# A change to a kernel

A Trainium2 kernel in raw Bass. Each change is traced through the code before it is run; then its result is given, and at the end why.

## The kernel

This version passes the check below. Parts that the changes do not touch are left out, as marked.

~~~python
from contextlib import ExitStack
import concourse.bass as bass
from concourse import mybir
F32 = mybir.dt.float32
U32 = mybir.dt.uint32
I32 = mybir.dt.int32
ALU = mybir.AluOpType
ACT = mybir.ActivationFunctionType
AX = mybir.AxisListType.X
P = 128
BATCH, LEN, D = 2, 2048, 256
TOK = BATCH * LEN
NT = TOK // P
KC = D // P
NB = 8
NS, DTR = 16, 32
NX = DTR + 2 * NS
E, H = 8, 512
HC = H // P
ROWW = D + 1
FT = (2 * TOK) // P + E - 1
FTP = FT + 1
CH = 512
NCH = TOK // CH
CPB = LEN // CH
TPC = CH // P
DG = 32
G = D // DG
NH = 4
RING = 4
UNITS = NCH * G
REST = UNITS + 2
SINGLE = 3
LAG = 3
SHARED = (3, 4, 6, 7)
SCAN_UNITS = {3: (0, 1), 6: (2, 3)}
XR, XT, YE = 6, 4, 3
CONST_LOADS, CONST2_LOADS = 5, 8
GRP = 8
NGRP = 2 * NT // GRP
HOT = 3
LN_SPLIT = dict(rows_v=(0, 2), rows_a=(2, 6), rows_p=(6, 8))
EARLY = 2
EPS_LN, EPS_NORM = 1e-5, 1e-12
BIG = 3.0e38
def program(nc, x_in, means_in, prompt_in, xproj_in, dtw_in, dtb_in, alog_in, ds_in, gate_in, w1_in, w3_in, w2_in, out):
    with ExitStack() as ctx:
        def sb(name, shape, dt=F32):
            return ctx.enter_context(nc.sbuf_tensor(name, shape, dt))
        def sem(name):
            return ctx.enter_context(nc.semaphore(name))
        def dram(name, shape):
            return nc.dram_tensor(name, shape, F32, kind="Internal").ap()
# ... lines 54 to 56 left out
        dd_d = dram("dd_d", [NCH * D, 2 * CH])
        ring = sb("ring", [P, RING, NH, CH])
        bc = sb("bc", [P, 2, 2, NH, CH])
        late = sb("late", [P, 2 * 2 * CH + 2 * TPC * D])
        dd = late[:, 0:2048].rearrange("p (s r c) -> p s r c", s=2, r=2)
        w1 = sb("w1", [P, E * KC * H])
        w3 = sb("w3", [P, E * KC * H])
        oh_b = [w3[:, h * GRP * 2 * FTP:(h + 1) * GRP * 2 * FTP].rearrange("p (t a j) -> p t a j", t=GRP, a=2)
                for h in range(HOT)]
        oh_a = [w3[:, 3456 + h * GRP * P:3456 + (h + 1) * GRP * P].rearrange("p (t j) -> p t j", t=GRP) for h in range(HOT)]
        spare = w3[:, 6528:7040]
        backwards = w3[:, 7040:7040 + FTP]
        iota128 = spare[:, 0:P]
        low = spare[:, 128:192]
        high = spare[:, 192:256]
        whole = spare[:, 256:320].bitcast(I32)
        posf2 = spare[:, 320:384]
        prf = spare[:, 384:448].rearrange("p (a t) -> p a t", a=2)
        idp1 = spare[:, 448:480]
        padid = spare[:, 480:481]
        w2x = sb("w2x", [P, NT * ROWW])
        w2 = w2x[:, 0:E * HC * D]
        row = w2x[:, :].rearrange("p (t c) -> p t c", c=ROWW)
        row_u = row.bitcast(U32)
        ya = [late[:, at:at + TPC * D].rearrange("p (t c) -> p t c", t=TPC) for at in (2048, 3072)]
        ids = sb("ids", [P, NT], U32)
        state = sb("state", [P, G * NH])
        aneg = sb("aneg", [P, G * NH])
        ident = sb("ident", [P, P])
        fold = sb("fold", [P, DG])
        skip = sb("skip", [P, D])
        dcol = sb("dcol", [P, KC])
        y1 = sb("y1", [P, P])
        tab = sb("tab", [P, FTP, 2])
        etab = sb("etab", [1, FTP], I32)
        need = sb("need", [1, FT - UNITS - 2], I32)
        pool = sb("pool", [P, 5128])
        xr = [pool[:, at:at + D] for at in (0, 256, 3072, 3328, 4352, 4608)]
        xt = [pool[:, at:at + D] for at in (512, 768, 3584, 3840)]
        sg = pool[:, 1024:2048].rearrange("p (s c) -> p s c", s=2)
        ht = pool[:, 2048:2560]
        ye = [pool[:, at:at + D] for at in (2560, 2816, 4096)]
        ye_last = bc[:, 0, 1, :, :].rearrange("p n c -> p (n c)")
        flat = ring[:, :, :, :].rearrange("p a b c -> p (a b c)")
        def prep_buffers(v, el1, osort):
            return dict(xsr=v[:, 0:TPC * (D + 1)].rearrange("p (t c) -> p t c", c=D + 1),
                        xd=v[:, 2056:2056 + CH // 2], el=[v[:, 2568:3080], el1],
                        dd=[v[:, 3080 + 1024 * h:4104 + 1024 * h].rearrange("p (k c) -> p k c", k=2) for h in range(KC)],
                        osort=osort)
        osort = [sb("osort0", [NB, CH])[:, :], sb("osort1", [NB, CH])[:, :]]
        prep = [prep_buffers(pool, late[:, 3072:3584], osort[0]),
                prep_buffers(flat, flat[:, 5128:5640], osort[1])]
        ut = [v.rearrange("p (k c) -> p k c", k=KC) for v in (pool[:, 1032:2056], flat[:, 6144:7168], flat[:, 1032:2056])]
        over = late[0:NB, 3584:4096]
        iota512 = sb("iota512", [NB, CH])
        xprojT = sb("xprojT", [P, KC, NX])
# ... lines 113 to 118 left out
        xin = ring[:, :, :, :].rearrange("p a b c -> p (a b c)").rearrange("p (t c) -> p t c", c=D)
        tmp = bc[:, :, :, :, :].rearrange("p a b c d -> p (a b c d)")
        room = [[tmp, 0, 2 * 2 * NH * CH], [late, 0, 4096]]
        def cut(n, parts=P):
            r = room[0] if room[0][1] + n <= room[0][2] else room[1]
            a = r[1]
            r[1] += n
            assert r[1] <= r[2]
            return r[0][0:parts, a:a + n]
# ... lines 128 to 168 left out
        etf = cut(FTP, 1)
        over_e = cut(FT - UNITS - 2, 1)
        need_f = cut(FT - UNITS - 2, 1)
        lo2 = cut(BATCH * NB, NB).rearrange("p (b k) -> p b k", b=BATCH)
        lo1 = cut(BATCH, NB)
# ... lines 174 to 180 left out
        pnat = cut(D, NS)
        xpnat = cut(D, NX)
        dtnat = cut(KC * DTR).rearrange("p (k r) -> p k r", k=KC)
        mT = cut(KC * NB).rearrange("p (k r) -> p k r", k=KC)
        pT = cut(KC * NS).rearrange("p (k r) -> p k r", k=KC)
        def ps(name, cols):
            return ctx.enter_context(nc.psum_tensor(name, [P, cols], F32))
        pb = ps("pb", 1024)
        fa = [ps("fa0", 512), ps("fa1", 512)]
        fb = [ps("fb0", 512), ps("fb1", 512)]
        pd = fb[1]
        pt = ps("pt", 512)
        py = ps("py", 512)
        pz = py
        rows_ps = [(fa[0][:, :], fb[0][:, :]), (pb[:, 0:512], pb[:, 512:1024])]
        x_ps = [fa[1][:, 0:CH // 2], fa[1][:, CH // 2:CH]]
        inv = py[:, 0:2 * FTP].rearrange("p (a j) -> p a j", a=2)
        delta_ps = [fb[1], pt]
        names = """passed x_in0 x_in1 const_in const2_in pad_ready xn_put w1_in w_in0 w_in1 w_in2 w_in3 w_in4 w_in5 w_in6 w_in7 w_landed ln_stats ln_var ln_sd rows_v rows_a rows_p
        ln_tr ln_ev ln_mm ln_lgt ln_back skip_ready acc_put pool_const dve_const small_tr small_cp cp_ready norm_sq
        norm_sqrt norm_ready sqrt_v sqrt_done chain masks_ready ranks_ready gap_ready exp_gap probs_ready pos_ready
        ffn_pos_ready pool_step xs_put0 xs_put1 oh_a_done oh_e_done oh_b_done oh_p_done inv_step etab_ready tab_ready aneg_exp xs_in0 xs_in1 pr_tr pr_ut pr_os pr_x
        pr_xd pr_dp0 pr_dp1 pr_dh0 pr_dh1 pr_ab pr_ex pr_ln pr_de pr_du bc_put0 bc_put1 dd_put00 dd_put01 dd_put10
        dd_put11 pr_ids pr_re bc_in dd_in0 dd_in1 exp_done du_put dbu_done scan_done low_kept h_ready hd_done hc_done sum_done state_cleared y1_done
        ytr_done ya_done hc_last xr_in0 xr_in1 xr_in2 xr_in3 xr_in4 xr_in5 xtr_done xt_done a_done b_done gate_done silu_done
        htr_done ht_done w2_done ye_done added""".split()
        S = {n: sem(n) for n in names}
        x_sem = [S["x_in0"], S["x_in1"]]
        dd_in = [S["dd_in0"], S["dd_in1"]]
        xr_in = [S[f"xr_in{k}"] for k in range(XR)]
        block = ctx.enter_context(nc.Block())
        def apart(eng):
            eng.sem_inc(S["passed"], 1)
        def shared(u):
            return u % G in SHARED and u != UNITS - 1
        def shares_by(u):
            return sum(shared(v) for v in range(u + 1))
        def rows_ready(eng, tiles):
            i, local = divmod(tiles - 1, 2 * TPC)
            for name, (a, b) in LN_SPLIT.items():
                count = (b - a) * i + min(max(local + 1 - a, 0), b - a)
                if count:
                    eng.wait_ge(S[name], count)
        def x_turned(j):
            return py if j == 0 else pt if j <= REST else pb
        def experts_by(u):
            return max(0, u)
        LAST_SCANS = UNITS
        FREE = LAST_SCANS + 1
        def scans_by(u):
            c, g = u // G, u % G
            return 0 if c == 0 else (c - 1) * TPC + sum(len(SCAN_UNITS[k]) for k in SCAN_UNITS if k <= g)
        def unit_of_expert(j):
            return min(j + 1, UNITS - 1)
        def weighed(j):
            return ye[j % YE] if j < FREE else ye_last[:, D * (j - FREE):D * (j - FREE) + D]
        def landed_expert(j):
            return 16 * (1 + j + 1 + scans_by(unit_of_expert(j)) + (TPC if j > LAST_SCANS else 0))
        def landed_scan(c, n):
            u = (c + 1) * G + next(k for k in SCAN_UNITS if n in SCAN_UNITS[k])
            return 16 * (1 + experts_by(u - 1) + c * TPC + n + 1)
        @block.sync
        def _(sp):
# ... lines 244 to 246 left out
            with sp.Fori(1, NCH // 2) as i:
                for h in range(2):
                    sp.wait_ge(x_sem[h], 16 * i)
                    apart(sp)
                    sp.dma_start(xin[:, bass.ds(8 * i + 4 * h, TPC), :],
                                 x_v[bass.ds(2 * i + h, 1), :, :, :].rearrange("o p j d -> (o p) j d")).then_inc(x_sem[h], 16)
            def load_up(e, w, src):
                sp.dma_start(w[:, e * KC * H:(e + 1) * KC * H].rearrange("p (k h) -> p k h", k=KC),
                             src[E - 1 - e].rearrange("(k p) h -> p k h", p=P)).then_inc(S["w1_in" if w is w1 else f"w_in{e}"], 16)
            acc_v = out[0:TOK, :].rearrange("(q j p) d -> q p j d", p=P, j=TPC)
            for q in range(NCH):
# ... lines 258 to 268 left out
            def load_sorted(c):
                sp.wait_ge(S[f"xs_put{c // CPB}"], 16 * NT // BATCH)
                if c >= 2:
                    sp.wait_ge(S["pr_tr"], c - 1)
                    sp.wait_ge(S["pr_ids"], c - 1)
                sp.dma_start(prep[c % 2]["xsr"], xs_v[c]).then_inc(S[f"xs_in{c % 2}"], 16)
            def store_dd(c):
                for h in range(KC):
                    sp.wait_ge(S["pr_du"], KC * c + h + 1)
                    sp.dma_start(dd_d[D * c + P * h:D * c + P * h + P, :],
                                 prep[c % 2]["dd"][h].rearrange("p k c -> p (k c)")).then_inc(S[f"dd_put{c % 2}{h}"], 16)
            def store_bc(c):
                sp.wait_ge(S["pr_xd"], c + 1)
                for n in range(2):
                    sp.dma_start(bc_d[c][:, CH // 2 * n:CH // 2 * n + CH // 2],
                                 prep[c % 2]["xd"][NX * n + DTR:NX * n + NX, :]).then_inc(S[f"bc_put{c % 2}"], 16)
            def load_dd(u):
                if u >= 2:
                    sp.wait_ge(S["exp_done"], u - 1)
                    sp.wait_ge(S["du_put"], u - 1)
                for q in range(P // DG):
                    sp.dma_start(dd[DG * q:DG * q + DG, u % 2, :, :].rearrange("p k c -> p (k c)"),
                                 dd_d[u * DG:u * DG + DG, :]).then_inc(dd_in[u % 2], 16)
            def load_bc(c, q):
                for r in range(2):
                    n = r * NS + NH * q
                    src = bc_d[c:c + 1, n:n + NH, :].rearrange("o n c -> o (n c)").to_broadcast([DG, NH * CH])
                    sp.dma_start(bc[DG * q:DG * q + DG, c % 2, r, :, :], src).then_inc(S["bc_in"], 16)
            def load_down(e):
                sp.dma_start(w2[:, e * HC * D:(e + 1) * HC * D].rearrange("p (k d) -> p k d", k=HC),
                             w2_in[E - 1 - e].rearrange("(k p) d -> p k d", p=P)).then_inc(S[f"w_in{e}"], 16)
            def count_landed(e):
                sp.wait_ge(S[f"w_in{e}"], 32)
                sp.sem_inc(S["w_landed"], 1)
# ... lines 303 to 337 left out
                    load_dd(1)
                    count_landed(1)
            for u in range(UNITS):
                c, g = u // G, u % G
                if u >= 2:
                    load_dd(u)
                for e in {2: range(EARLY, 5), 3: range(5, E)}.get(u, ()):
                    load_up(e, w3, w3_in)
                    load_down(e)
                if u == 3:
                    for e in range(EARLY, E):
                        count_landed(e)
                if u == 3:
                    for n in range(KC * 2):
                        sp.wait_ge(S[f"dd_put{n // 2}{n % 2}"], 16 * NCH // 2)
                    for n in range(2):
                        sp.wait_ge(S[f"bc_put{n}"], 32 * NCH // 2)
                if g == 4 and c + 1 < NCH:
                    if c:
                        sp.wait_ge(S["hc_done"], G * c)
                        sp.wait_ge(S["hd_done"], len(SHARED) * c)
                    sp.wait_ge(S["bc_in"], 128 * (c + 1))
                if g >= 4 and c + 1 < NCH:
                    load_bc(c + 1, g - 4)
        @block.gpsimd
        def _(po):
            po.memset(ident[:, :], 0.0).then_inc(S["pool_step"], 1)
            po.memset(fold[:, :], 0.0).then_inc(S["pool_step"], 1)
            po.memset(tri, 1.0).then_inc(S["pool_step"], 1)
            po.wait_ge(S["pool_step"], 3)
            po.affine_select(out=ident[:, :], in_=ident[:, :], compare_op=ALU.not_equal, fill=1.0, base=0,
                             pattern=[[-1, P]], channel_multiplier=1).then_inc(S["pool_const"], 1)
            for q in range(P // DG):
                po.affine_select(out=fold[:, :], in_=fold[:, :], compare_op=ALU.not_equal, fill=1.0, base=-DG * q,
                                 pattern=[[-1, DG]], channel_multiplier=1).then_inc(S["pool_step"], 1)
                po.wait_ge(S["pool_step"], 4 + q)
            po.affine_select(out=tri, in_=tri, compare_op=ALU.is_gt, fill=0.0, base=0,
                             pattern=[[1, P]], channel_multiplier=-1).then_inc(S["pool_const"], 1)
            po.iota(row_u.bitcast(I32)[:, :, D:D + 1], [[P, NT], [0, 1]], base=0, channel_multiplier=1).then_inc(S["pool_const"], 1)
            po.iota(iota128, [[1, P]], base=0, channel_multiplier=0, allow_small_or_imprecise_dtypes=True).then_inc(S["pool_const"], 1)
            po.iota(backwards, [[-1, FTP]], base=FT - 1, channel_multiplier=0, allow_small_or_imprecise_dtypes=True).then_inc(S["pool_const"], 1)
            po.iota(idp1, [[P, NT]], base=1, channel_multiplier=1, allow_small_or_imprecise_dtypes=True).then_inc(S["pool_const"], 1)
            po.iota(padid, [[0, 1]], base=TOK + 1, channel_multiplier=1, allow_small_or_imprecise_dtypes=True).then_inc(S["pool_const"], 1)
            po.iota(km8, [[1, NB]], base=-NB, channel_multiplier=0, allow_small_or_imprecise_dtypes=True).then_inc(S["pool_const"], 1)
            po.iota(jt, [[-1, FTP]], base=FT - 1, channel_multiplier=0, allow_small_or_imprecise_dtypes=True).then_inc(S["pool_const"], 1)
            po.iota(c512, [[CH, NCH]], base=0, channel_multiplier=0, allow_small_or_imprecise_dtypes=True).then_inc(S["pool_const"], 1)
            po.iota(iota512[:, :], [[1, CH]], base=0, channel_multiplier=0, allow_small_or_imprecise_dtypes=True).then_inc(S["pool_const"], 1)
            def scatter(dst, index, t, done):
                po.indirect_dma_start(dst[:, :], bass.IndirectOffsetOnAxis(ap=index[:, t:t + 1], axis=0),
                                      row[:, t, 0:dst.shape[1]], None).then_inc(done, 16)
            for i in range(NCH // 2):
# ... lines 389 to 399 left out
            def gather(j):
                if j >= XR:
                    po.wait_ge(S["xtr_done"], j - XR + 1)
                po.indirect_dma_start(xr[j % XR], None, xn_d[:, :],
                                      bass.IndirectOffsetOnAxis(ap=tab.bitcast(U32)[:, j, 0:1], axis=0)).then_inc(xr_in[j % XR], 16)
            def add_expert(j, others=None):
                po.wait_ge(S["ye_done"], j + 2)
                if others is None:
                    po.wait_ge(S["added"], landed_expert(j) - 16)
                else:
                    po.wait_ge(S["added"], others)
                    apart(po)
                po.indirect_dma_start(out[:, :], bass.IndirectOffsetOnAxis(ap=tab.bitcast(U32)[:, j, 0:1], axis=0),
                                      weighed(j), None, compute_op=ALU.add).then_inc(S["added"], 16)
            def add_scan(c, n, after):
                po.wait_ge(S["ya_done"], G * (c + 1))
                po.wait_ge(S["added"], after)
                po.indirect_dma_start(out[:, :], bass.IndirectOffsetOnAxis(ap=ids[:, TPC * c + n:TPC * c + n + 1], axis=0),
                                      ya[c % 2][:, n, :], None, compute_op=ALU.add).then_inc(S["added"], 16)
            def multiply(u, states):
                r = ring[:, u % RING, states, :].rearrange("p n c -> p (n c)")
                return po.tensor_tensor(r, r, bc[:, u // G % 2, 1, states, :].rearrange("p n c -> p (n c)"), ALU.mult)
            po.wait_ge(S["xn_put"], 16 * (NCH + 1))
            po.wait_ge(S["pr_tr"], NCH - 1)
# ... lines 424 to 432 left out
            for u in range(UNITS):
# ... lines 434 to 445 left out
                elif split < NH // 2:
                    done = multiply(u, slice(split, NH // 2))
                done.then_inc(S["hc_done"], 1)
                if j >= 0:
                    add_expert(j)
# ... lines 451 to 457 left out
            for j in range(FREE + 1, FT):
                k = j - FREE - 1
                add_expert(j, po.value_load(need[0:1, k:k + 1], min_val=landed_expert(FREE) - 16, max_val=landed_expert(FT - 1)))
            po.wait_ge(S["added"], landed_expert(FT - 1))
        @block.scalar
        def _(ac):
# ... lines 464 to 485 left out
            ac.wait_ge(S["dve_const"], 1)
            ac.copy(cpT[:, DTR + NS:NX], py[0:NB, 0:NS]).then_inc(S["cp_ready"], 1)
            def deviation(i):
                ac.wait_ge(S["ln_var"], i + 1)
                ac.activation(sd, rt, ACT.Sqrt).then_inc(S["ln_sd"], 1)
            def normalize(i):
                ac.wait_ge(S["ln_stats"], i + 1)
                for t in range(2 * TPC * i + LN_SPLIT["rows_a"][0], 2 * TPC * i + LN_SPLIT["rows_a"][1]):
                    ac.activation(row[:, t, 0:D], xin[:, t, :], ACT.Identity, bias=shift[:, t:t + 1],
                                  scale=rstd[:, t:t + 1]).then_inc(S["rows_a"], 1)
# ... lines 496 to 517 left out
            def take_u(c):
                ac.wait_ge(S["pr_tr"], c + 1)
                if c >= 3:
                    ac.wait_ge(S["pr_x"], c - 2)
                    ac.wait_ge(S["pr_du"], KC * (c - 2))
                for k in range(KC):
                    ac.copy(ut[c % 3][:, k, :], rows_ps[c % 2][k]).then_inc(S["pr_ut"], 1)
            def take_x(c):
                xd = prep[c % 2]["xd"]
                ac.wait_ge(S["pr_x"], c + 1)
                if c >= 2:
                    ac.wait_ge(S[f"bc_put{c % 2}"], 32 * (c // 2))
                    for h in range(KC):
                        ac.wait_ge(S[f"pr_dp{h}"], c - 1)
                ac.copy(xd, x_ps[c % 2]).then_inc(S["pr_xd"], 1)
            def softplus_abs(c):
                for h in range(KC):
                    ac.wait_ge(S[f"pr_dp{h}"], c + 1)
                    if c >= 2:
                        ac.wait_ge(S["pr_de"], KC * (c - 2) + h + 1)
                    ac.activation(prep[c % 2]["el"][h], delta_ps[h][:, :], ACT.Abs, bias=dtb[:, h:h + 1]).then_inc(S["pr_ab"], 1)
            def softplus_exp(c):
                for h in range(KC):
                    e = prep[c % 2]["el"][h]
                    ac.wait_ge(S["pr_ab"], KC * c + h + 1)
                    ac.activation(e, e, ACT.Exp, scale=-1.0).then_inc(S["pr_ex"], 1)
            def softplus_ln(c):
                for h in range(KC):
                    e = prep[c % 2]["el"][h]
                    ac.wait_ge(S["pr_ex"], KC * c + h + 1)
                    ac.activation(e, e, ACT.Ln, bias=1.0).then_inc(S["pr_ln"], 1)
            def exps(u):
                ac.wait_ge(dd_in[u % 2], 64 * (u // 2 + 1))
                if u == 0:
                    ac.wait_ge(S["pr_tr"], NCH)
                    ac.wait_ge(S["pr_ids"], NCH)
                    ac.wait_ge(S["pr_du"], KC * (NCH - 2))
                elif u == 1:
                    ac.wait_ge(S["pr_du"], KC * NCH)
                    ac.wait_ge(S["bc_put1"], 32 * NCH // 2)
                    ac.wait_ge(S["dd_put10"], 16 * NCH // 2)
                elif u == 2:
                    ac.wait_ge(S["dd_put11"], 16 * NCH // 2)
                if u >= RING:
                    ac.wait_ge(S["sum_done"], u - RING + 1)
                g = u % G
                for n in range(NH):
                    ins = ac.activation(ring[:, u % RING, n, :], dd[:, u % 2, 0, :], ACT.Exp,
                                        scale=aneg[:, NH * g + n:NH * g + n + 1])
                ins.then_inc(S["exp_done"], 1)
            def put_du(u):
                if u:
                    ac.wait_ge(S["dbu_done"], 2 * u)
                else:
                    ac.wait_ge(dd_in[0], 64)
                    ac.wait_ge(S["pr_re"], KC * NCH)
                ac.copy(pd[:, :], dd[:, u % 2, 1, :]).then_inc(S["du_put"], 1)
            def take_y(u):
                c, g = u // G, u % G
                ac.wait_ge(S["ytr_done"], u + 1)
                if u + 1 < UNITS:
                    ac.wait_ge(S["sum_done"], u + 2)
                if g == 0 and c >= 2:
                    ac.wait_ge(S["added"], landed_scan(c - 2, TPC - 1))
                ac.copy(ya[c % 2][:, :, DG * g:DG * g + DG], pz[:, 384:512].rearrange("p (j d) -> p j d", j=TPC)).then_inc(S["ya_done"], 1)
            def take_sum(u):
                ac.wait_ge(S["sum_done"], u + 1)
                if u:
                    ac.wait_ge(S["ytr_done"], u)
                ac.copy(y1[:, :], pz[:, 256:384]).then_inc(S["y1_done"], 1)
            def evac_xt(j):
                ac.wait_ge(S["xtr_done"], j + 1)
                if j == 2:
                    ac.wait_ge(S["dd_put00"], 16 * NCH // 2)
                ac.copy(xt[j % XT], x_turned(j)[:, 0:D]).then_inc(S["xt_done"], 1)
            def weigh(g):
                ac.wait_ge(S["oh_b_done"], g + 1)
                for t in range(GRP):
                    at = GRP * g + t
                    ins = ac.activation(oh_b[g % HOT][:, t, 1, :], oh_b[g % HOT][:, t, 1, :], ACT.Copy,
                                        scale=prf[:, at // NT, at % NT:at % NT + 1])
                ins.then_inc(S["oh_p_done"], 1)
# ... lines 600 to 604 left out
            for c in range(NCH):
                if c + 1 < NCH:
                    take_u(c + 1)
                softplus_abs(c)
                softplus_exp(c)
                if c + 1 < NCH:
                    take_x(c + 1)
                else:
                    evac_xt(0)
                softplus_ln(c)
                if c == 0:
                    weigh(NGRP - 1)
            ac.wait_ge(S["aneg_exp"], 2)
            def gate(j):
                ac.wait_ge(S["a_done"], j + 1)
                if j >= 2:
                    ac.wait_ge(S["htr_done"], j - 1)
                ac.activation(sg[:, j % 2, :], fa[j % 2][:, :], ACT.Silu).then_inc(S["gate_done"], 1)
            def evac_ht(j):
                ac.wait_ge(S["htr_done"], j + 1)
                if j == 0:
                    ac.wait_ge(S["bc_put0"], 32 * NCH // 2)
                ac.copy(ht, pt[:, :]).then_inc(S["ht_done"], 1)
            def evac_y(j):
                ac.wait_ge(S["w2_done"], j + 1)
                if j >= FREE:
                    ac.wait_ge(S["hc_done"], G * (NCH - 1))
                    ac.wait_ge(S["hd_done"], len(SHARED) * (NCH - 1))
                elif j >= YE:
                    ac.wait_ge(S["added"], landed_expert(j - YE))
                elif j == 2:
                    ac.wait_ge(S["dd_put01"], 16 * NCH // 2)
                ac.activation(weighed(j), py[:, 0:D], ACT.Copy, scale=tab[:, j, 1:2]).then_inc(S["ye_done"], 1)
            ac.sem_inc(S["ye_done"], 1)
            put_du(0)
            exps(0)
            ac.preload_act_table_set("silu_and_others")
            gate(0)
            evac_xt(1)
            ac.preload_act_table_set("exp_and_others")
            exps(1)
            for j in range(1, FT):
                u = j
                first = j < SINGLE or j % 2
                if first:
                    ac.preload_act_table_set("silu_and_others")
                    if j > 1:
                        gate(j)
                if u < UNITS:
                    put_du(u)
                if j == 1:
                    gate(j)
                evac_ht(j - 1)
                if first:
                    if j >= SINGLE:
                        gate(j + 1)
                    if u + 1 < UNITS:
                        ac.preload_act_table_set("exp_and_others")
                if LAG < u <= UNITS + LAG:
                    take_y(u - LAG - 1)
                if LAG <= u < UNITS + LAG:
                    take_sum(u - LAG)
                ahead = j + 1 if j < SINGLE else j + 2
                if ahead < FT:
                    evac_xt(ahead)
                if u + 1 < UNITS:
                    exps(u + 1)
                evac_y(j - 1)
                if j == SINGLE - 1:
                    evac_xt(j + 2)
            evac_ht(FT - 1)
            evac_y(FT - 1)
        @block.vector
        def _(ve):
            chained = [0]
            def link(ins, base=0):
                chained[0] += 1
                ins.then_inc(S["chain"], 1)
                ve.wait_ge(S["chain"], base + chained[0])
            ve.memset(wg[:, :, 2 * NB:DG], 0.0)
            ve.memset(pad, 0.0).then_inc(S["pad_ready"], 1)
            ve.memset(ones, 1.0)
            ve.memset(state[:, :], 0.0)
            link(ve.memset(cpT[:, :], 0.0))
            ve.engine_nop().then_inc(S["dve_const"], 1)
            ve.wait_ge(S["const_in"], 16 * CONST_LOADS)
            ve.tensor_tensor_reduce(mjunk, mnat, mnat, 1.0, 0.0, ALU.mult, ALU.add, msum).then_inc(S["norm_sq"], 1)
            ve.wait_ge(S["norm_sqrt"], 1)
            link(ve.tensor_scalar(mrec, mrec, EPS_NORM, None, ALU.max))
            link(ve.reciprocal(mrec, mrec))
            ve.tensor_scalar(mnrm, mnat, mrec, None, ALU.mult).then_inc(S["norm_ready"], 1)
            before_ln = chained[0]
            LN_LINKS = 7
            with ve.Fori(0, NCH // 2) as i:
                base = i * LN_LINKS
                q8 = 2 * TPC * i
                for h in range(2):
                    ve.wait_ge(x_sem[h], 16 * (i + 1))
                    for t in range(TPC * h, TPC * h + TPC):
                        ins = ve.bn_stats(stats[:, t, :], xin[:, bass.ds(q8 + t, 1), :].rearrange("p o d -> p (o d)"))
                link(ins, base)
                apart(ve)
                for t in range(2 * TPC):
                    ins = ve.bn_aggr(mv[:, t, :], stats[:, t, :])
                link(ins, base)
                ve.tensor_copy(var[:, bass.ds(q8, 2 * TPC)], mv[:, :, 1])
                ve.tensor_copy(mean[:, bass.ds(q8, 2 * TPC)], mv[:, :, 0])
                ve.tensor_scalar(rt, mv[:, :, 1], EPS_LN, None, ALU.add).then_inc(S["ln_var"], 1)
                ve.wait_ge(S["ln_var"], i + 1)
                ve.wait_ge(S["ln_sd"], i + 1)
                link(ve.reciprocal(rs, sd), base)
                link(ve.tensor_tensor(sd, rs, rs, ALU.mult), base)
                link(ve.tensor_tensor(sd, sd, rt, ALU.mult), base)
                link(ve.tensor_scalar(sd, sd, -0.5, 1.5, ALU.mult, ALU.add), base)
                link(ve.tensor_tensor(rs, rs, sd, ALU.mult), base)
                ve.scalar_tensor_tensor(shift[:, bass.ds(q8, 2 * TPC)], mv[:, :, 0], -1.0, rs, ALU.mult, ALU.mult)
                ve.tensor_copy(rstd[:, bass.ds(q8, 2 * TPC)], rs).then_inc(S["ln_stats"], 1)
                for t in range(*LN_SPLIT["rows_v"]):
                    ve.tensor_scalar(row[:, bass.ds(q8 + t, 1), 0:D].rearrange("p o d -> p (o d)"),
                                     xin[:, bass.ds(q8 + t, 1), :].rearrange("p o d -> p (o d)"),
                                     mv[:, t, 0:1], rs[:, t:t + 1], ALU.subtract, ALU.mult).then_inc(S["rows_v"], 1)
            assert chained[0] - before_ln == LN_LINKS
# ... lines 727 to 734 left out
            def over_k(v):
                return v.rearrange("p (t o) -> p t o", o=1).to_broadcast([P, NT, NB])
            def over_t(v):
                return v.rearrange("p (o k) -> p o k", o=1).to_broadcast([P, NT, NB])
            def first_largest(src, top, onehot):
                link(ve.tensor_reduce(top, src, AX, ALU.max))
                link(ve.tensor_tensor(eq, src, over_k(top), ALU.is_equal))
                link(ve.tensor_tensor(eq, eq, over_t(km8), ALU.mult))
                link(ve.tensor_reduce(mn8, eq, AX, ALU.min))
                link(ve.tensor_tensor(onehot, over_t(km8), over_k(mn8), ALU.is_equal))
# ... lines 745 to 758 left out
            def tiles_last(v, kind):
                return v[:, 0:half].rearrange("p (b k i) -> p b k i", **by_i) if kind == 0 else \
                    v[:, half:2 * half].rearrange("p (k i) -> p k i", k=NB)
            def running_sum(a):
                link(ve.tensor_tensor_scan(cs[:, a:a + half], ones[:, 0:half], cn[:, a:a + half], 0.0, ALU.mult, ALU.add))
                link(ve.tensor_tensor(ex[:, a:a + half], cs[:, a:a + half], cn[:, a:a + half], ALU.subtract))
# ... lines 765 to 812 left out
            def cluster_rows(c):
                if c >= 2:
                    ve.wait_ge(S["pr_x"], c - 1)
                if c:
                    ve.wait_ge(S["pr_os"], c)
                osort = prep[c % 2]["osort"]
                link(ve.tensor_scalar(over, iota512[:, :], hi_c[:, c:c + 1], None, ALU.is_ge))
                ve.scalar_tensor_tensor(osort, iota512[:, :], lo_c[:, c:c + 1], over, ALU.is_ge, ALU.subtract).then_inc(S["pr_os"], 1)
# ... lines 821 to 838 left out
            def slot_table():
                ve.wait_ge(S["inv_step"], NGRP)
                link(ve.tensor_scalar(tab[:, :, 1], inv[:, 0, :], 0.0, padid, ALU.is_equal, ALU.mult))
                link(ve.scalar_tensor_tensor(tab.bitcast(U32)[:, :, 0], inv[:, 0, :], -1.0, tab[:, :, 1], ALU.add, ALU.add))
                ve.tensor_copy(tab[:, :, 1], inv[:, 1, :]).then_inc(S["tab_ready"], 1)
            def take_ids(c):
                ve.wait_ge(S[f"xs_in{c % 2}"], 16 * (c // 2 + 1))
                ve.tensor_copy(ids[:, TPC * c:TPC * c + TPC], prep[c % 2]["xsr"].bitcast(U32)[:, :, D]).then_inc(S["pr_ids"], 1)
            def prepare(c):
# ... lines 848 to 860 left out
                for h in range(KC):
# ... lines 862 to 864 left out
                    ve.wait_ge(S["pr_re"], n + 1)
                    ve.tensor_tensor(delta, delta, buf["el"][h], ALU.add).then_inc(S["pr_de"], 1)
                    ve.wait_ge(S["pr_de"], n + 1)
                    ve.wait_ge(S["pr_ut"], KC * (c + 1))
                    ve.tensor_tensor(du, delta, ut[c % 3][:, h, :], ALU.mult).then_inc(S["pr_du"], 1)
            def half_unit(u, half2):
# ... lines 871 to 877 left out
                if u and half2 == 0 and shared(u - 1):
                    ve.wait_ge(S["hd_done"], shares_by(u - 1))
                    ve.wait_ge(S["low_kept"], shares_by(u - 1))
                ve.tensor_tensor(pb[:, :].rearrange("p (n c) -> p n c", n=2),
                                 pd[:, :].rearrange("p (o c) -> p o c", o=1).to_broadcast([P, 2, CH]),
                                 bc[:, c % 2, 0, 2 * half2:2 * half2 + 2, :], ALU.mult).then_inc(S["dbu_done"], 1)
                ve.wait_ge(S["dbu_done"], 2 * u + half2 + 1)
                if half2 == 0:
                    ve.wait_ge(S["exp_done"], u + 1)
                for m in range(2):
                    n = 2 * half2 + m
                    r, b = ring[:, u % RING, n, :], pb[:, CH * m:CH * m + CH]
                    ve.tensor_tensor_scan(b if n == NH - 1 and shared(u) else r, r, b, state[:, NH * g + n:NH * g + n + 1],
                                          ALU.mult, ALU.add).then_inc(S["scan_done"], 1)
            def keep_states(u):
                g = u % G
                ve.wait_ge(S["scan_done"], 4 * u + 4)
                if not shared(u):
                    ve.tensor_reduce(state[:, NH * g:NH * g + NH], ring[:, u % RING, :, CH - 1:CH], AX, ALU.max).then_inc(S["h_ready"], 1)
                    return
                top = pb[:, CH:2 * CH]
                ve.tensor_reduce(state[:, NH * g:NH * g + NH - 1], ring[:, u % RING, 0:NH - 1, CH - 1:CH], AX, ALU.max).then_inc(S["h_ready"], 1)
                ve.tensor_tensor(ring[:, u % RING, NH - 1, :], top, bc[:, u // G % 2, 1, NH - 1, :], ALU.mult).then_inc(S["hd_done"], 1)
                ve.tensor_copy(state[:, NH * g + NH - 1:NH * g + NH], top[:, CH - 1:CH]).then_inc(S["low_kept"], 1)
            def expert_table():
                last = NB - 1
                link(ve.tensor_tensor(ge[:, :, 0:last], jt.rearrange("p (j o) -> p j o", o=1).to_broadcast([1, FTP, last]),
                                      ct[0:1, 0:last].rearrange("p (o k) -> p o k", o=1).to_broadcast([1, FTP, last]), ALU.is_lt))
                link(ve.tensor_reduce(etf, ge[:, :, 0:last], AX, ALU.add))
                tail = slice(FREE + 1, FT)
                link(ve.tensor_tensor(over_e, etf[:, tail], etf[:, FREE:FT - 1], ALU.not_equal))
                link(ve.tensor_scalar(need_f, jt[:, tail], -16.0, float(landed_expert(FREE) - 16 + 16 * (FT - 1 - FREE)), ALU.mult, ALU.add))
                link(ve.tensor_tensor(over_e, over_e, need_f, ALU.mult))
                link(ve.tensor_tensor_scan(need_f, ones[0:1, 0:FT - FREE - 1], over_e, float(landed_expert(FREE) - 16), ALU.mult, ALU.max))
                ve.tensor_copy(need[:, :], need_f)
                ve.tensor_copy(etab[:, :], etf).then_inc(S["etab_ready"], 1)
# ... lines 914 to 922 left out
                    slot_table()
            def silu(j):
                ve.wait_ge(S["gate_done"], j + 1)
                ve.wait_ge(S["b_done"], j + 1)
                t = sg[:, j % 2, :]
                ve.tensor_tensor(t, t, fb[0][:, :], ALU.mult).then_inc(S["silu_done"], 1)
            for u in range(UNITS):
                if u:
                    silu(u)
                half_unit(u, 0)
                half_unit(u, 1)
                keep_states(u)
                if u == 0:
                    silu(u)
                if u + 1 == G * CPB:
                    ve.wait_ge(S["h_ready"], u + 1)
                    ve.wait_ge(S["low_kept"], shares_by(u))
                    ve.memset(state[:, :], 0.0).then_inc(S["state_cleared"], 1)
                    ve.wait_ge(S["state_cleared"], 1)
            last_u = UNITS - 1
            ve.wait_ge(S["h_ready"], UNITS)
            r = ring[:, last_u % RING, NH // 2:NH, :].rearrange("p n c -> p (n c)")
            ve.tensor_tensor(r, r, bc[:, last_u // G % 2, 1, NH // 2:NH, :].rearrange("p n c -> p (n c)"),
                             ALU.mult).then_inc(S["hc_last"], 1)
            for j in range(UNITS, FT):
                silu(j)
        @block.tensor
        def _(pe):
            pe.wait_ge(S["const_in"], 16 * CONST_LOADS)
            pe.wait_ge(S["pool_const"], 1)
            pe.wait_ge(S["norm_ready"], 1)
            for k in range(KC):
                cols = slice(P * k, P * k + P)
                pe.transpose(pt[:, NX * k:NX * k + NX], xpnat[:, cols], ident[0:NX, 0:NX])
                pe.transpose(pt[:, 128 + NB * k:136 + NB * k], mnrm[:, cols], ident[0:NB, 0:NB])
                pe.transpose(pt[:, 144 + NB * k:152 + NB * k], mnat[:, cols], ident[0:NB, 0:NB])
                pe.transpose(pt[:, 160 + NS * k:176 + NS * k], pnat[:, cols], ident[0:NS, 0:NS])
                for at in (0, NX):
                    ins = pe.matmul(pt[at:at + DTR, 192 + P * k:192 + P * k + P], dtnat[:, k, :], ident[:, :], start=True,
                                    stop=True, tile_position=(0, at))
            ins.then_inc(S["small_tr"], 1)
            pe.wait_ge(S["small_cp"], 6)
            for k in range(KC):
                ins = pe.matmul(py[0:NB, 0:NS], mT[:, k, :], pT[:, k, :], start=(k == 0), stop=(k == KC - 1))
            ins.then_inc(S["ln_mm"], 2)
            pe.wait_ge(S["cp_ready"], 1)
            def turn_tokens(q):
                h = q % 2
                if q > 1:
                    pe.wait_ge(S["ln_ev"], 2 * (q - 1))
                for t in range(TPC):
                    rows_ready(pe, TPC * q + t + 1)
                    for k, dst in enumerate((fa[h], fb[h])):
                        ins = pe.transpose(dst[:, P * t:P * t + P], row[:, TPC * q + t, P * k:P * k + P], ident[:, :])
                ins.then_inc(S["ln_tr"], 1)
            def turn_logits(q):
                pe.wait_ge(S["ln_lgt"], q + 1)
                return pe.transpose(pb[:, P * q:P * q + P], lgT, ident[:, :])
# ... lines 981 to 1000 left out
            def turn_rows(c):
                pe.wait_ge(S[f"xs_in{c % 2}"], 16 * (c // 2 + 1))
                if c == 0:
                    pe.wait_ge(S["ln_ev"], 2 * NCH)
                elif c == 1:
                    pe.wait_ge(S["ffn_pos_ready"], 1)
                else:
                    pe.wait_ge(S["pr_ut"], KC * (c - 1))
                for t in range(TPC):
# ... lines 1010 to 1039 left out
            def fold_states(u):
                pe.wait_ge(S["hc_done"], u + 1)
                if u + 1 == UNITS:
                    pe.wait_ge(S["hc_last"], 1)
                if shared(u):
                    pe.wait_ge(S["hd_done"], shares_by(u))
                if u:
                    pe.wait_ge(S["y1_done"], u)
# ... lines 1048 to 1052 left out
            def turn_y(u):
                pe.wait_ge(S["y1_done"], u + 1)
                if u:
                    pe.wait_ge(S["ya_done"], u)
                pe.transpose(pz[:, 384:512], y1[:, :], ident[:, :]).then_inc(S["ytr_done"], 1)
            def invert(g):
                pe.wait_ge(S["oh_a_done"], g + 1)
                pe.wait_ge(S["oh_p_done"], g + 1)
                for t in range(GRP):
                    ins = pe.matmul(py[:, 0:2 * FTP], oh_a[g % HOT][:, t, :], oh_b[g % HOT][:, t, :, :].rearrange("p a j -> p (a j)"),
                                    start=(g == 0 and t == 0), stop=(g == NGRP - 1 and t == GRP - 1))
                ins.then_inc(S["inv_step"], 1)
            for g in range(NGRP - 3):
# ... lines 1066 to 1075 left out
            def turn_x(j):
                pe.wait_ge(xr_in[j % XR], 16 * (j // XR + 1))
                if j > REST:
                    pe.wait_ge(S["scan_done"], NH * UNITS)
                    pe.wait_ge(S["xt_done"], j)
                for k in range(KC):
                    ins = pe.transpose(x_turned(j)[:, P * k:P * k + P], xr[j % XR][:, P * k:P * k + P],
                                       ident[:, :])
                ins.then_inc(S["xtr_done"], 1)
            def expert_of(j):
                return pe.value_load(etab[0:1, j:j + 1], min_val=0, max_val=E - 1)
            def expert_landed(j, e):
                if j <= G:
                    pe.wait_ge(S["w_landed"], e + 1)
                    apart(pe)
            def turn_h(j):
                pe.wait_ge(S["silu_done"], j + 1)
                ahead = j + 2 if j + 1 < SINGLE else j + 3
                pe.wait_ge(S["xt_done"], min(ahead, FT))
                for k in range(HC):
                    ins = pe.transpose(pt[:, P * k:P * k + P], sg[:, j % 2, P * k:P * k + P], ident[:, :])
                ins.then_inc(S["htr_done"], 1)
            def up(j, e, w, dst, done):
                for k in range(KC):
                    ins = pe.matmul(dst[:, :], xt[j % XT][:, P * k:P * k + P],
                                    w[:, bass.ds(e * (KC * H) + H * k, H)], start=(k == 0), stop=(k == KC - 1))
                ins.then_inc(done, 1)
            def up_gate(j, e):
                pe.wait_ge(S["xt_done"], j + 1)
                if j >= 2:
                    pe.wait_ge(S["gate_done"], j - 1)
                up(j, e, w1, fa[j % 2], S["a_done"])
            def up_value(j, e):
                expert_landed(j, e)
                if j:
                    pe.wait_ge(S["silu_done"], j)
                up(j, e, w3, fb[0], S["b_done"])
            def down(j, e):
                for k in range(KC):
                    pe.matmul(py[:, P * k:P * k + P], xt[j % XT][:, P * k:P * k + P], skip[:, P * k:P * k + P], start=(k == 0),
                              stop=False)
                pe.wait_ge(S["ht_done"], j + 1)
                for k in range(HC):
                    ins = pe.matmul(py[:, 0:D], ht[:, P * k:P * k + P],
                                    w2[:, bass.ds(e * (HC * D) + D * k, D)], start=False, stop=(k == HC - 1))
                ins.then_inc(S["w2_done"], 1)
            pe.wait_ge(S["w1_in"], 16 * E)
            pe.wait_ge(S["skip_ready"], KC)
            pe.wait_ge(S["tab_ready"], 1)
            turn_x(0)
            e_down = expert_of(0)
            pe.wait_ge(S["pr_ut"], KC * (NCH - 1))
            up_gate(0, e_down)
            pe.wait_ge(S["pr_ab"], KC * NCH)
            pe.wait_ge(S["pr_re"], KC * NCH)
            pe.wait_ge(S["pr_xd"], NCH)
            turn_x(1)
            up_value(0, e_down)
            e_up = expert_of(1)
            for j in range(1, FT):
                u = j
                e_next = expert_of(j + 1) if j + 1 < FT else None
                if j == G + 1:
                    pe.wait_ge(S["w_landed"], E)
                if j < SINGLE:
                    up_gate(j, e_up)
                    up_value(j, e_up)
                    turn_h(j - 1)
                else:
                    up_value(j, e_up)
                    turn_h(j - 1)
                    if j % 2:
                        up_gate(j + 1, e_next)
                pe.wait_ge(S["ye_done"], j)
                if LAG < u <= UNITS + LAG:
                    turn_y(u - LAG - 1)
                if LAG <= u < UNITS + LAG:
                    fold_states(u - LAG)
                pe.wait_ge(S["ht_done"], j)
                ahead = j + 1 if j < SINGLE else j + 2
                if ahead < FT:
                    turn_x(ahead)
                if LAG < u <= UNITS + LAG:
                    pe.wait_ge(S["ya_done"], u - LAG)
                if LAG <= u < UNITS + LAG:
                    pe.wait_ge(S["y1_done"], u - LAG + 1)
                down(j - 1, e_down)
                if j == SINGLE - 1:
                    pe.wait_ge(S["xt_done"], j + 2)
                    turn_x(j + 2)
                if j >= SINGLE - 1 and j % 2 == 0 and j + 1 < FT:
                    up_gate(j + 1, e_next)
                e_down, e_up = e_up, e_next
            turn_h(FT - 1)
            pe.wait_ge(S["ye_done"], FT)
            down(FT - 1, e_down)
_INS = ["L0_attn_x", "L0_attn_means", "L0_attn_prompt_weight", "L0_attn_x_proj_weight", "L0_attn_dt_projs_weight",
        "L0_attn_dt_projs_bias", "L0_attn_A_logs", "L0_attn_Ds", "L0_ffn_w_gate", "L0_ffn_w1", "L0_ffn_w3", "L0_ffn_w2"]
_OUTS = [((TOK + P, D), "float32")]
def kernel(**inputs):
# ... lines 1176 to 1181 left out
    for name in _INS:
        a = _np.ascontiguousarray(inputs[name])
        arrays[f"in_{name}_dram"] = a
        args.append(nc.dram_tensor(f"in_{name}_dram", a.shape, _mybir.dt.from_np(a.dtype), kind="ExternalInput").ap())
    for i, (shape, dtype) in enumerate(_OUTS):
        dt = _mybir.dt.from_np(_np.dtype(dtype))
        args.append(nc.dram_tensor(f"out_{i}_dram", shape, dt, kind="ExternalOutput").ap())
# ... lines 1189 to 1193 left out
~~~

## The check

Each version is built for the chip and then run in the instruction-level simulator with its race detector on. The run must end, and the outputs must be finite and agree with the reference within bounds. A version can fail by a data race, a semaphore race, a deadlock, NaN or inf, wrong values, a read of memory that it has not written, or a refusal by the build. The simulator fills memory that was never written with NaN and refuses most reads of bytes that still belong to an earlier tile. The race detector takes semaphore waits and drains, with what follows from them, as order. Queue order serves between TensorE's matmuls and transposes, except in the row-tile case below; on another engine it does not order a compute instruction's write after an earlier compute instruction's read, whatever the distance. It also counts as data races, when nothing orders them, two engines on one PSUM bank and 32-partition quadrant, reads included; two matmuls from different row tiles of one tiling mode into one bank and quadrant; and two Pool instructions in which different Q7 cores both read or both write the same 16 partitions, the cores being counted from each operand's start partition. A wait on an engine's compute instruction covers its earlier compute instructions. Most reads of SBUF or PSUM bytes last written under another tensor's name are refused, padding included.

## Change 1, to the kernel above

~~~diff
--- before.py
+++ after.py
@@ -85,6 +85,8 @@
         ident = sb("ident", [P, P])
         fold = sb("fold", [P, DG])
         skip = sb("skip", [P, D])
+        d_row = bc[:, 0, 0, 0, 0:D]
+        by_d = bc[:, 0, 0, 1:NH, :].rearrange("p n (h d) -> p (n h) d", d=D)
         dcol = sb("dcol", [P, KC])
         y1 = sb("y1", [P, P])
         tab = sb("tab", [P, FTP, 2])
@@ -202,7 +204,7 @@
         ffn_pos_ready pool_step xs_put0 xs_put1 oh_a_done oh_e_done oh_b_done oh_p_done inv_step etab_ready tab_ready aneg_exp xs_in0 xs_in1 pr_tr pr_ut pr_os pr_x
         pr_xd pr_dp0 pr_dp1 pr_dh0 pr_dh1 pr_ab pr_ex pr_ln pr_de pr_du bc_put0 bc_put1 dd_put00 dd_put01 dd_put10
         dd_put11 pr_ids pr_re bc_in dd_in0 dd_in1 exp_done du_put dbu_done scan_done low_kept h_ready hd_done hc_done sum_done state_cleared y1_done
-        ytr_done ya_done hc_last xr_in0 xr_in1 xr_in2 xr_in3 xr_in4 xr_in5 xtr_done xt_done a_done b_done gate_done silu_done
+        ytr_done ya_done hc_last d_in by_d_done xr_in0 xr_in1 xr_in2 xr_in3 xr_in4 xr_in5 xtr_done xt_done a_done b_done gate_done silu_done
         htr_done ht_done w2_done ye_done added""".split()
         S = {n: sem(n) for n in names}
         x_sem = [S["x_in0"], S["x_in1"]]
@@ -359,6 +361,8 @@
                     sp.wait_ge(S["bc_in"], 128 * (c + 1))
                 if g >= 4 and c + 1 < NCH:
                     load_bc(c + 1, g - 4)
+            sp.wait_ge(S["dbu_done"], 2 * G * (NCH - 1))
+            sp.dma_start(d_row, ds_in.rearrange("(o d) -> o d", o=1).to_broadcast([P, D])).then_inc(S["d_in"], 16)
         @block.gpsimd
         def _(po):
             po.memset(ident[:, :], 0.0).then_inc(S["pool_step"], 1)
@@ -627,10 +631,7 @@
                 ac.copy(ht, pt[:, :]).then_inc(S["ht_done"], 1)
             def evac_y(j):
                 ac.wait_ge(S["w2_done"], j + 1)
-                if j >= FREE:
-                    ac.wait_ge(S["hc_done"], G * (NCH - 1))
-                    ac.wait_ge(S["hd_done"], len(SHARED) * (NCH - 1))
-                elif j >= YE:
+                if j >= YE:
                     ac.wait_ge(S["added"], landed_expert(j - YE))
                 elif j == 2:
                     ac.wait_ge(S["dd_put01"], 16 * NCH // 2)
@@ -669,11 +670,11 @@
                     evac_xt(ahead)
                 if u + 1 < UNITS:
                     exps(u + 1)
-                evac_y(j - 1)
+                if j - 1 < FREE:
+                    evac_y(j - 1)
                 if j == SINGLE - 1:
                     evac_xt(j + 2)
             evac_ht(FT - 1)
-            evac_y(FT - 1)
         @block.vector
         def _(ve):
             chained = [0]
@@ -944,8 +945,22 @@
             r = ring[:, last_u % RING, NH // 2:NH, :].rearrange("p n c -> p (n c)")
             ve.tensor_tensor(r, r, bc[:, last_u // G % 2, 1, NH // 2:NH, :].rearrange("p n c -> p (n c)"),
                              ALU.mult).then_inc(S["hc_last"], 1)
+            def skip_rows(j):
+                ve.wait_ge(xr_in[j % XR], 16 * (j // XR + 1))
+                ve.scalar_tensor_tensor(by_d[:, j - FREE, :], xr[j % XR], tab[:, j, 1:2], d_row, ALU.mult, ALU.mult).then_inc(S["by_d_done"], 1)
+            def weigh_rows(j):
+                ve.wait_ge(S["w2_done"], j + 1)
+                ve.wait_ge(S["by_d_done"], j - FREE + 1)
+                ve.scalar_tensor_tensor(weighed(j), py[:, 0:D], tab[:, j, 1:2], by_d[:, j - FREE, :], ALU.mult, ALU.add).then_inc(S["ye_done"], 1)
+            ve.wait_ge(S["hc_done"], G * (NCH - 1))
+            ve.wait_ge(S["d_in"], 16)
             for j in range(UNITS, FT):
                 silu(j)
+                if j >= FREE:
+                    skip_rows(j)
+                if j > FREE:
+                    weigh_rows(j - 1)
+            weigh_rows(FT - 1)
         @block.tensor
         def _(pe):
             pe.wait_ge(S["const_in"], 16 * CONST_LOADS)
@@ -1111,13 +1126,13 @@
                     pe.wait_ge(S["silu_done"], j)
                 up(j, e, w3, fb[0], S["b_done"])
             def down(j, e):
-                for k in range(KC):
+                for k in range(KC if j < FREE else 0):
                     pe.matmul(py[:, P * k:P * k + P], xt[j % XT][:, P * k:P * k + P], skip[:, P * k:P * k + P], start=(k == 0),
                               stop=False)
                 pe.wait_ge(S["ht_done"], j + 1)
                 for k in range(HC):
                     ins = pe.matmul(py[:, 0:D], ht[:, P * k:P * k + P],
-                                    w2[:, bass.ds(e * (HC * D) + D * k, D)], start=False, stop=(k == HC - 1))
+                                    w2[:, bass.ds(e * (HC * D) + D * k, D)], start=(k == 0 and j >= FREE), stop=(k == HC - 1))
                 ins.then_inc(S["w2_done"], 1)
             pe.wait_ge(S["w1_in"], 16 * E)
             pe.wait_ge(S["skip_ready"], KC)
~~~

### Trace

1. The hunks in order.
 - New views: `d_row = bc[:, 0, 0, 0, 0:D]` and `by_d` over `bc[:, 0, 0, 1:NH, :]`.
 - Two semaphores, `d_in` and `by_d_done`.
 - SP waits on `dbu_done`, then loads `d_row` from `ds_in`.
 - `evac_y` loses its `FREE` branch with the `hc_done` and `hd_done` waits, and Activation calls it only for j-1 < FREE. The last call goes.
 - Vector gets `skip_rows` and `weigh_rows` for j >= FREE, reading `xr`, `tab` and `py`, writing `by_d` and `ye_last`, and incrementing `ye_done`.
 - `down` drops the skip matmuls for j >= FREE and sets `start` on the first expert matmul.

2. Constants: NCH=8, G=8, UNITS=64, FT=2*4096/128+7=71, FREE=65. The Vector tail covers j=65..70, six tiles. `by_d` merges 3 rows of 512 into 6 rows of 256, so index 0..5 fits. `ye_last` is r=1 of slot 0 and the new views are r=0, so they are disjoint. `weighed(70)` ends at column 1536 of 2048.

3. Who else uses slot 0, r=0? Chunk 6 (units 48..55) is its last chunk; chunk 7 uses slot 1. SP waits `dbu_done >= 2*8*7 = 112`, which is unit 55's second half, so Vector's reads are over before `d_row` lands. For write after write, SP at c=6, g=4 waits `bc_in` >= 128*7 = 896, all loads of chunks 0..6; the slot-1 load of chunk 7 is elsewhere. The detector does not take Vector's queue as ordering `by_d`'s write after Vector's own reads. However, `half_unit` has `ve.wait_ge(S["dbu_done"], 2 * u + half2 + 1)`, a wait on the completion of those very reads. Closed.

4. `ye_last` against chunk 6's readers. Pool's `multiply` reads r=1, and Vector waits `hc_done >= 56`, units 0..55. Does the lost `hd_done` wait matter? The Vector `hd_done` instruction reads only state NH-1 = 3, columns 1536..2047, which no `weighed(j)` touches. In addition, later `half_unit` calls wait `hd_done` for shared units. Nothing is left open there.

5. `skip_rows` reads `xr[j % 6]`. At j=65 the slot is 5 and the wait is 16*(10+1)=176; gathers 5, 11, ..., 65 make 11 increments. At j=70 the slot is 4 and the wait is 192; gathers 4, ..., 70 make 12. Could a later gather overwrite a row that Vector still reads? The gather guard waits only on `xtr_done`, which does not cover Vector, but the next user of slot 5 would be j=71=FT, and 76 for slot 4. No such gather exists, so each wait meets the last fill. These are tokens on partitions with D on the columns, matching `d_row` broadcast over 128 partitions.

6. Operands: `xr`, `d_row` and `by_d` are all SBUF starting at partition 0, so the two-input quadrant hazard does not arise. `weigh_rows` has one PSUM tensor (`py`) plus SBUF `by_d`, within the one-PSUM-input limit stated in the Trainium skill's PSUM page. The scalar `tab[:, j, 1:2]` is [P, 1] fp32. `tab` was written by Vector; PE waits `tab_ready` before the expert work, and Vector waits on PE's `b_done`, so that write is ordered. `by_d` is read after its own `by_d_done` wait, and `d_row` after `d_in` >= 16. The `ds_in` view needs a one-dimensional input; its shape is that of the array passed in `inputs`, which is not shown.

7. The `py` bank also holds `pz`. Can Vector's read meet another engine there?
 - PE iteration 66: `fold_states(63)` and `turn_y(62)` run, then waits on `ya_done` 63 and `y1_done` 64 come before `down(65)`. Activation's bank reads are therefore done before `w2_done` reaches 66.
 - `weigh_rows(65)` waits `w2_done` 66.
 - PE iteration 67 waits `ye_done` 67 before `turn_y(63)`. Activation's `take_y(63)` waits on `ytr_done` 64, hence also after Vector's read.
 - `down(66)` waits `ya_done` 64. Afterwards only `down` and Vector use the bank, alternating through `w2_done` and `ye_done`.
 - Before that, `evac_y(64)` by Activation is covered by `ye_done` 66 ahead of `down(65)`.
No two engines overlap on the bank.

8. `ye_done` now has two incrementers. Initial 1 plus Activation's 65 gives 66. Vector's first increment follows `w2_done` 66, issued after PE's wait on `ye_done` 66, so all Activation increments precede it. `add_expert(65)` waits 67, which only `weigh_rows(65)` gives; the last reaches 72 for j=70. Each value has one possible source.

9. Cycle test. Vector's order is silu(65), skip(65), silu(66), skip(66), weigh(65), silu(67), skip(67), weigh(66).
 - silu(66) needs `up_value(66)` at the start of PE iteration 66, and gate(66), from Activation iteration 65 and PE's `up_gate(66)` in iteration 65.
 - weigh(65) needs `down(65)`, whose waits include `ht_done` 66, `ye_done` 66 and take_sum(63); none needs weigh(65).
 - Iteration 67: `up_value(67)` needs silu(66), then `ye_done` 67 needs weigh(65), queued ahead of silu(67).
 - Last: iteration 70's `up_value(70)` needs silu(69), and its `ye_done` 70 is weigh(68), which stands between skip(69) and silu(70). silu(70) then allows `turn_h(70)`; weigh(69) gives `ye_done` 71, `down(70)` follows, then weigh(70).
 - SP reaches the `d_row` load after `load_dd(63)`, needing `exp_done` and `du_put` of 62, before the Vector tail matters.
Every wait is fed by earlier work.

10. What did the removed `evac_y` calls order? `evac_ht(j)` rewrites `ht` after `htr_done` j+1; `turn_h(j)` stands behind `down(j-1)` on PE, and a wait on a PE instruction covers its earlier ones. `evac_xt` likewise waits on `xtr_done`, behind the older uses of the `xt` slot. The removed waits are not needed.

11. Values. `start` on k=0 over `py[:, 0:D]` clears the bank's bits and overwrites; k=1..3 add. `fold_states` holds no open group, and its sum was read first. Formerly the result was (skip + expert) * weight; now it is expert * weight + x * weight * D. The fill of `skip` lies in lines left out; its 128-column diagonal-like use with `dcol` fits D from `ds_in`. Padding rows have defined `xr` and `tab`, as before.

12. No fault was found. The riskiest new access is Vector's read of `py[:, 0:D]` in a bank shared with `pz`, closed by `pe.wait_ge(S["ye_done"], j)` on one side and the `w2_done` wait on the other. The remaining doubt is `ds_in`'s shape and the exact fill of `skip`. The forecast is a pass.

Verdict before the run: it passes the check (chance of passing: 88 in 100).

### Result

The version passed the check. It also gave the right result on a Trainium2 chip.

## Why change 1 passed

A near version failed with a data race:

~~~text
RaceCondition: Single-core race (core 0)
WRITE(bc) without proper synchronization with prior op READ(bc) which is DVE instruction #879, but this WRITE is only synchronized with DVE instructions through #877.
Prior Instruction I-5781 : DVE TensorScalarPtr wait:S[by_d_done]>=1 out=[dt.float32@bc_set+2048:[[8192, 128], [1, 256]]] in=[dt.float32@py_set:[[512, 128], [1, 256]], dt.float32@tab_set+131:[[144, 128], [1, 1]], dt.float32@bc_set+768:[[8192, 128], [1, 256]]] op0=AluOpType.mult reverse0=False op1=AluOpType.add reverse1=False apply_transpose=False is_tensor_scalar_addr=False is_scalar_tensor_tensor=True is_tensor_tensor_scan=False negate_second_output=False  update:S[ye_done]++1
[cut]
~~~

From that version to this one:

~~~diff
--- before.py
+++ after.py
@@ -87,5 +87,5 @@
         skip = sb("skip", [P, D])
         d_row = bc[:, 0, 0, 0, 0:D]
-        by_d = [bc[:, 0, 0, 1, D * h:D * h + D] for h in range(2)]
+        by_d = bc[:, 0, 0, 1:NH, :].rearrange("p n (h d) -> p (n h) d", d=D)
         dcol = sb("dcol", [P, KC])
         y1 = sb("y1", [P, P])
@@ -948,9 +948,9 @@
             def skip_rows(j):
                 ve.wait_ge(xr_in[j % XR], 16 * (j // XR + 1))
-                ve.scalar_tensor_tensor(by_d[j % 2], xr[j % XR], tab[:, j, 1:2], d_row, ALU.mult, ALU.mult).then_inc(S["by_d_done"], 1)
+                ve.scalar_tensor_tensor(by_d[:, j - FREE, :], xr[j % XR], tab[:, j, 1:2], d_row, ALU.mult, ALU.mult).then_inc(S["by_d_done"], 1)
             def weigh_rows(j):
                 ve.wait_ge(S["w2_done"], j + 1)
                 ve.wait_ge(S["by_d_done"], j - FREE + 1)
-                ve.scalar_tensor_tensor(weighed(j), py[:, 0:D], tab[:, j, 1:2], by_d[j % 2], ALU.mult, ALU.add).then_inc(S["ye_done"], 1)
+                ve.scalar_tensor_tensor(weighed(j), py[:, 0:D], tab[:, j, 1:2], by_d[:, j - FREE, :], ALU.mult, ALU.add).then_inc(S["ye_done"], 1)
             ve.wait_ge(S["hc_done"], G * (NCH - 1))
             ve.wait_ge(S["d_in"], 16)
~~~

The fragile place is Vector's reuse of the `by_d` rows. `skip_rows(j)` writes a row and `weigh_rows(j)` reads it one expert later, while `skip_rows(j + 1)` has already run. The check states the deciding rule: queue order on an engine other than TensorE does not order a compute instruction's write after an earlier compute instruction's read.

The near version had two rows, picked by `by_d[j % 2]`. The printed instruction waits `S[by_d_done]>=1` and reads `bc_set+768`, which is 512 + 256, row 1: it is `weigh_rows(65)`, #879. The cut message does not name the write; it is likely `skip_rows(67)`, the next user of that row. Before it stands `silu(67)`, whose `b_done` wait reaches back through `up_value(67)` to `silu_done` of `silu(66)`. Counting back from #879 past `skip_rows(66)`, that is #877, the limit in the message. PE's wait on `ye_done` 67 comes only after `up_value(67)`, so it cannot help.

`by_d[:, j - FREE, :]` gives j = 65 to 70 the rows 0 to 5, each written once, so no such write follows a read. The older Vector reads of those bytes as chunk 6's `bc` are closed by `ve.wait_ge(S["dbu_done"], 2 * u + half2 + 1)`.

The trace in hindsight. The forecast was right. Step 2 found six distinct rows, but only as a bounds check, and step 3 applied the queue rule to the old `bc` readers alone. That a row is never rewritten after `weigh_rows` reads it, the point on which the near version failed, was not said. Steps 7 to 9 carry the `py` sharing, the `ye_done` counts and the absence of a cycle. Steps 6 and 11 left open the shape of `ds_in` and the fill of `skip`; the pass and the right chip result settle both for this input. Parts of `half_unit` and `fold_states` are left out, which steps 3 and 7 touch.

To carry over. When a change gives Vector a scratch row that one instruction writes and a later one reads, find the next write to that row and a semaphore wait or an explicit drain covering the read, or confirm, as here, that each row is written once.
